# A change to a kernel

A Trainium2 kernel in raw Bass. Each change is traced through the code before it is run; then its result is given, and at the end why.

## The inputs

From the reference program:

~~~python
kernel_name = 'mk_gnn_ffn_d4_gnn_r8_9f68f3'
~~~

The reference program's inputs, by name, type and shape:

~~~text
x: float32 [2500, 256]
src: int32 [80000]
dst: int32 [80000]
L0_gnn_W_l: float32 [256, 256]
L0_gnn_W_r: float32 [256, 256]
L0_gnn_b_r: float32 [256]
L0_ffn_Wr: float32 [256, 8]
L0_ffn_br: float32 [8]
L0_ffn_W1: float32 [8, 256, 512]
L0_ffn_b1: float32 [8, 512]
L0_ffn_W2: float32 [8, 512, 256]
L0_ffn_b2: float32 [8, 256]
L0_ffn_gamma: float32 [256]
L0_ffn_beta: float32 [256]
L1_gnn_W: float32 [256, 256]
L1_gnn_b: float32 [256]
L1_gnn_gamma: float32 [256]
L1_gnn_beta: float32 [256]
L1_ffn_router_w1: float32 [256, 128]
L1_ffn_router_b1: float32 [128]
L1_ffn_router_w2: float32 [128, 6]
L1_ffn_router_b2: float32 [6]
L1_ffn_expert_w1: float32 [6, 256, 256]
L1_ffn_expert_b1: float32 [6, 256]
L1_ffn_expert_w2: float32 [6, 256, 256]
L1_ffn_expert_b2: float32 [6, 256]
L1_ffn_expert_w3: float32 [6, 256, 256]
L1_ffn_expert_b3: float32 [6, 256]
L2_gnn_W1: float32 [256, 1024]
L2_gnn_b1: float32 [1024]
L2_gnn_W2: float32 [1024, 256]
L2_gnn_b2: float32 [256]
L2_ffn_gamma: float32 [256]
L2_ffn_beta: float32 [256]
L2_ffn_Wr: float32 [256, 8]
L2_ffn_br: float32 [8]
L2_ffn_W1: float32 [8, 256, 512]
L2_ffn_b1: float32 [8, 512]
L2_ffn_W2: float32 [8, 512, 256]
L2_ffn_b2: float32 [8, 256]
L3_gnn_W: float32 [256, 64]
L3_gnn_Wl: float32 [4, 64]
L3_gnn_Wr: float32 [4, 64]
L3_gnn_b: float32 [64]
L3_ffn_Wr: float32 [256, 8]
L3_ffn_br: float32 [8]
L3_ffn_W1: float32 [8, 256, 256]
L3_ffn_b1: float32 [8, 256]
L3_ffn_g1: float32 [8, 256]
L3_ffn_be1: float32 [8, 256]
L3_ffn_m1: float32 [8, 256]
L3_ffn_v1: float32 [8, 256]
L3_ffn_W2: float32 [8, 256, 256]
L3_ffn_b2: float32 [8, 256]
L3_ffn_g2: float32 [8, 256]
L3_ffn_be2: float32 [8, 256]
L3_ffn_m2: float32 [8, 256]
L3_ffn_v2: float32 [8, 256]
L3_ffn_Wo: float32 [8, 256, 256]
L3_ffn_bo: float32 [8, 256]
~~~

## The kernel

This version passes the check below. Parts that the changes do not touch are left out, as marked.

~~~python
from contextlib import ExitStack
import concourse.bass as bass
from concourse import mybir
F32 = mybir.dt.float32
F32R = mybir.dt.float32r
F16 = mybir.dt.float16
I32 = mybir.dt.int32
ALU = mybir.AluOpType
ACT = mybir.ActivationFunctionType
AX = mybir.AxisListType
P = 128
N = 2500
D = 256
DK = D // P
NT = -(-N // P)
NP = NT * P
BLK = 512
NB = NP // BLK
TB = BLK // P
# ... lines 20 to 43 left out
ds = bass.ds
HEADS, DO = 4, 64
DA = DO + 1
PW = 4 * DA
class Steps:
    def __init__(self, eng, sem, base=0):
        self.eng, self.sem, self.n = eng, sem, base
    def step(self, ins):
        ins.then_inc(self.sem, 1)
        self.n = self.n + 1
    def join(self, ins):
        self.step(ins)
        self.eng.wait_ge(self.sem, self.n)
class Mem:
    pass
def rows(ap):
    return ap.rearrange("(k p) n -> p k n", p=P)
def per_partition(ap):
    return ap.rearrange("(k p) -> p k", p=P)
def phase_setup(nc, m, x, src, dst):
    sem = nc.alloc_semaphore
    main_in, tail_in, edges_in = sem("main_in"), sem("tail_in"), sem("edges_in")
    tail_zeroed, made, dve_own = sem("tail_zeroed"), sem("consts_made"), sem("setup_dve")
    turned, turned_rng, turned_row = sem("edges_turned"), sem("range_turned"), sem("range_row")
    full = N // P
    NH = NS // 2
# ... lines 70 to 87 left out
        def _(sp):
            sp.dma_start(edge_i[0:NG, 0, :], src.rearrange("(p e) -> p e", p=NG)).then_inc(edges_in, 16)
            sp.dma_start(edge_i[0:NG, 1, :], dst.rearrange("(p e) -> p e", p=NG)).then_inc(edges_in, 16)
            sp.dma_start(m.x[:, 0:full, :], x[0:full * P, :].rearrange("(t p) d -> p t d", p=P)).then_inc(main_in, 16)
            sp.wait_ge(tail_zeroed, 1)
            sp.dma_start(m.x[0:N - full * P, full, :], x[full * P:N, :]).then_inc(tail_in, 16)
            sp.wait_ge(main_in, 16)
            sp.wait_ge(tail_in, 16)
# ... lines 96 to 173 left out
        def _(act):
            act.wait_ge(made, 1)
            act.activation(m.spare_col[:, 0:1], m.ones[:, 0:1], ACT.Sqrt)
            act.wait_ge(turned, 2 * GC)
            for i in range(2):
                act.activation(m.edge_col[:, i, 0:NCOL, :].rearrange("p (g k) d -> p k g d", k=GC),
                               ps[:, 2 * i:2 * i + 2, :, :].rearrange("p b q n -> p (b q) n")[:, 0:GC, 0:NG].unsqueeze(3)
                               .to_broadcast([P, GC, NG, 2]), ACT.Copy)
# ... lines 182 to 210 left out
    sem = nc.alloc_semaphore
    dve_own, root, spread, diag, copied, topped, top_turned = (
        sem(f"deg_{s}") for s in ("dve", "root", "spread", "diag", "copied", "topped", "top_turned"))
    loaded, w_turned, w_copied = (sem(f"wturn_{s}") for s in ("loaded", "turned", "copied"))
    x_turned, x_copied = sem("x_turned"), sem("x_copied")
    consts, flagged, ranked, picked, numbered, indexed, fetched, kept, stored, written = (
        sem(f"spare_{s}") for s in ("consts", "flagged", "ranked", "picked", "numbered", "indexed", "fetched",
                                    "kept", "stored", "rows_written"))
# ... lines 219 to 243 left out
        def _(sp):
            for i, (w, _o) in enumerate(mats):
                sp.dma_start(w_in[:, i, :, :], rows(w)).then_inc(loaded, 16)
            for landed, count in all_stored:
                sp.wait_ge(landed, count)
            sp.sem_inc(written, 1)
            sp.wait_ge(kept, 1)
            sp.dma_start(m.A_high[NT - 1, first:P, :], low[first:P, 1, :]).then_inc(stored, 16)
            sp.wait_ge(stored, 16)
# ... lines 253 to 380 left out
    sem = nc.alloc_semaphore
# ... lines 382 to 572 left out
def phase_norm(nc, m, name, src, out, outT=None, gamma=None, beta=None, scale=None, finish=None, kept=None, twice=False):
    sem = nc.alloc_semaphore
    dve_own, want_root, root, rooted, normed, ready = (
        sem(f"{name}_{s}") for s in ("dve", "want_root", "root", "rooted", "normed", "ready"))
# ... lines 577 to 580 left out
    with (
        nc.sbuf_tensor(f"{name}_st", [P, NT, 6], F32) as st,
        nc.sbuf_tensor(f"{name}_mean", [P, NT], F32) as mean,
        nc.sbuf_tensor(f"{name}_var", [P, NT], F32) as var,
# ... lines 585 to 593 left out
        def _(sp):
            if gamma is not None:
                sp.dma_start(gb[:, 1, :], beta.partition_broadcast(P)).then_inc(affine_in, 16)
                sp.dma_start(gb[:, 0, :], gamma.partition_broadcast(P)).then_inc(affine_in, 16)
            if kept is not None:
                for b in range(NB):
                    sp.wait_ge(ready, (b + 1) * TB)
                    sp.dma_start(kept[b * BLK:(b + 1) * BLK, :].rearrange("(t p) d -> p t d", p=P),
                                 part(out, b)).then_inc(stored, 16)
                sp.wait_ge(stored, 16 * NB)
# ... lines 604 to 640 left out
        def _(pool):
            if shift_x:
                pool.wait_ge(affine_in, 32)
                for b in range(NB):
                    xv = part(m.x, b)
                    pool.tensor_tensor(xv, xv, gb[:, 1:2, :].to_broadcast([P, TB, D]), ALU.add).then_inc(shifted, 1)
# ... lines 647 to 675 left out
def phase_gather(nc, m, name, y, kind, w=None, w_self=None, bias=None, gamma=None, beta=None, kept=None):
    sem = nc.alloc_semaphore
# ... lines 678 to 682 left out
    with (
# ... lines 684 to 690 left out
        nc.sbuf_tensor(f"{name}_stat", [P, 2, 3, NT], F32) as stat,
# ... lines 692 to 694 left out
        nc.psum_tensor(f"{name}_lin", [P, TB, D], F32) as lin,
        nc.psum_tensor(f"{name}_lin2", [P, TB, D], F32) as lin2,
        nc.psum_tensor(f"{name}_nps", [P, DK, BLK], F32) as nps,
# ... lines 698 to 895 left out
def softmax_steps(own, dve, exp, lg, top, tmp, T, EX):
    def wide(a):
        return a.unsqueeze(2).to_broadcast([P, T, EX])
    own.join(dve.tensor_reduce(top, lg, AX.X, ALU.max))
    own.join(dve.tensor_tensor(lg, lg, wide(top), ALU.subtract))
    exp()
    own.join(dve.tensor_reduce(tmp, lg, AX.X, ALU.add))
    own.join(dve.reciprocal(tmp, tmp))
    own.join(dve.tensor_tensor(lg, lg, wide(tmp), ALU.mult))
# ... lines 905 to 922 left out
def top2_steps(own, dve, exp, lg, s, no, wd, T, EX):
    def wide(a):
        return a.unsqueeze(2).to_broadcast([P, T, EX])
    top2_picks(own, dve, lg, s, no, T, EX)
    top2_weights(own, dve, exp, s)
    own.join(dve.tensor_tensor(s.hot1, s.hot1, wide(s.w1), ALU.mult))
    own.join(dve.tensor_tensor(s.hot2, s.hot2, wide(s.w2), ALU.mult))
    own.join(dve.tensor_tensor(wd, s.hot1, s.hot2, ALU.add))
def weight_views(m, widths):
    flat, at, views = m.xn[:, :, :].rearrange("p t d -> p (t d)"), 0, []
    for w_in, w_out in zip([D] + widths, widths + [D]):
        size = 2 * (w_in // P) * w_out
# ... lines 935 to 1058 stand in the diff
    r.EX, r.RB, r.held, r.func, r.mats = EX, RB, held, func, mats
    r.NH = NH = len(widths)
    NL = NH + 1
    r.outs = outs = widths + [D]
    r.KT = KT = [w // P for w in [D] + widths]
    r.FT = FT = [w // P for w in widths]
# ... lines 1065 to 1071 left out
    loaded, dve_own, want_exp, exped, logits, pe_hid, act_hid, consts = (
        sem(f"{name}_{s}") for s in ("loaded", "dve", "want_exp", "exped", "logits", "pe_hid", "act_hid", "consts"))
    counted, ranked, hot_high, hot_part, hot_low, ordered, rows_in, bias_turned, known, bo_in = (
# ... lines 1075 to 1078 left out
    r.w_in = [[sem(f"{name}_w{i}_in{u}") for u in range(2)] for i in range(NL)]
    KR = 1 if kind == "mlp" else DK
# ... lines 1081 to 1086 left out
    with ExitStack() as ctx:
        sb = lambda n, shape, dt=F32: ctx.enter_context(nc.sbuf_tensor(f"{name}_{n}", shape, dt))
# ... lines 1089 to 1091 left out
        r.b_sb = [sb(f"b{i}", [P, EX, FT[i]]) for i in range(NH)]
        r.bo_sb = sb("bo", [P, EX, D])
        with ExitStack() as wctx:
# ... lines 1095 to 1098 left out
            with ExitStack() as rctx:
                rb = lambda n, shape, dt=F32: rctx.enter_context(nc.sbuf_tensor(f"{name}_{n}", shape, dt))
                b_rows = [rb(f"b_rows{i}", [EX * FT[i], P]) for i in range(NH)]
                wr_sb, br_sb = rb("wr", [P, KR, EX]), rb("br", [P, EX])
# ... lines 1103 to 1253 left out
                        def exp():
                            dve.sem_inc(want_exp, 1)
                            asked[0] += 1
                            dve.wait_ge(exped, asked[0])
# ... lines 1258 to 1316 left out
def routed_blocks(nc, m, name, r):
    sem = nc.alloc_semaphore
    EX, RT, RB, NBK, NH, FT, KT = r.EX, r.RT, r.RB, r.NBK, r.NH, r.FT, r.KT
    XB, YB = 4, 2
# ... lines 1321 to 1323 left out
    PARTS = ((0, 0), (0, 1), (1, 0))
# ... lines 1325 to 1342 left out
    with ExitStack() as ctx:
        sb = lambda n, shape, dt=F32: ctx.enter_context(nc.sbuf_tensor(f"{name}_{n}", shape, dt))
# ... lines 1345 to 1348 left out
        tps = ctx.enter_context(nc.psum_tensor(f"{name}_tps", [P, TPB, DK, RB], F32))
        h_ps = [ctx.enter_context(nc.psum_tensor(f"{name}_hps{i}", [P, FT[i], BLK], F32)) for i in range(NH)]
        y_ps = ctx.enter_context(nc.psum_tensor(f"{name}_yps", [P, 2, BLK // D, D], F32))
        with nc.Block() as block:
            @block.sync
            def _(sp):
                def weights(i, b):
                    if b + 2 < NBK:
                        sp.wait_ge(w_low[i], b + 1)
                        r.load_weights(sp, b + 2, i)
                stages(weights, nothing, nothing, nothing)
# ... lines 1360 to 1480 left out
def routed_sum(nc, m, name, pair_w, pair_y):
    sem = nc.alloc_semaphore
# ... lines 1483 to 1485 left out
    with nc.sbuf_tensor(f"{name}_pairs", [P, 2, NT, D], F32) as pairs, nc.Block() as block:
        @block.sync
        def _(sp):
            for b in range(NB):
                whole = min(TB, N // P - b * TB)
                for u in range(2):
                    row = u * NP + b * BLK
                    sp.dma_start(pairs[:, u, b * TB:b * TB + whole, :],
                                 pair_y[row:row + whole * P, :].rearrange("(t p) d -> p t d", p=P)).then_inc(got[b], 16)
                    if whole < TB:
                        row += whole * P
                        sp.dma_start(pairs[0:first, u, NT - 1, :], pair_y[row:row + first, :]).then_inc(got[b], 16)
        @block.vector
        def _(dve):
            own = Steps(dve, own_sem)
            for b in range(NB):
                dve.wait_ge(got[b], 64 if b == NB - 1 else 32)
                for u in range(2):
                    for t in range(b * TB, (b + 1) * TB):
                        R = first if t == NT - 1 else P
                        ins = dve.scalar_tensor_tensor(m.x[0:R, t, :], pairs[0:R, u, t, :], pair_w[0:R, u, t:t + 1],
                                                       m.x[0:R, t, :], ALU.mult, ALU.add)
# ... lines 1508 to 1515 stand in the diff
    KT = [DK] + FT
    NL = NH + 1
    YC, HC = TB + 1, FT[-1] + 1
    w_in = [sem(f"{name}_w_in{u}") for u in range(2)]
# ... lines 1520 to 1526 stand in the diff
    h_low = [sem(f"{name}_h{i}_low") for i in range(NH)]
    if picked:
        RX, wr, br, bout = picked
# ... lines 1530 to 1535 stand in the diff
        xT_flat = m.xT[:, :, :].rearrange("p k n -> p (k n)")
        w_sb, h_sb, h_at = weight_views(m, widths), [], 0
        for i in range(NH):
# ... lines 1539 to 1541 left out
        b_sb = [sb(f"b{i}", [P, 2, 2, FT[i]]) for i in range(NH)]
# ... lines 1543 to 1545 left out
        PARTS = ((0, 0), (0, 1), (1, 0))
        if picked:
            r = Mem()
            wr_sb, br_sb = sb("wr", [P, DK, RX]), sb("br", [P, RX])
            lg, wd, mean = sb("lg", [P, 1, RX]), sb("wd", [P, 1, RX]), sb("mean", [P, DK])
            spare = m.xn[:, :, :].rearrange("p t d -> p (t d)")[:, NT * D - 1024:]
            bo_sb, mean_w, w_row = spare[:, 0:D], spare[:, D:2 * D].rearrange("p (k n) -> p k n", k=DK), spare[:, 2 * D:2 * D + P]
# ... lines 1553 to 1558 stand in the diff
            v_rows = [sb(f"vr{i}", [EX * FT[i], 5, P]) for i in range(NH)]
            v_sb = [sb(f"v{i}", [P, 5, EX * FT[i]]) for i in range(NH)]
            kept = [nc.dram_tensor(f"{name}_kept{i}", (P, 2, EX * FT[i]), F32, kind="Internal").ap() for i in range(NH)]
        h_ps = [ctx.enter_context(nc.psum_tensor(f"{name}_hps{i}", [P, FT[i], BLK], F32)) for i in range(NH)]
        y_ps = ctx.enter_context(nc.psum_tensor(f"{name}_yps", [P, TB, BLK], F32))
        block = ctx.enter_context(nc.Block())
        per_pair = 2 * NB
        pairs = EX // 2
        def load_pair(eng, e2):
            for u in range(2):
                e = e2 * 2 + u
                if picked:
# ... lines 1571 to 1586 stand in the diff
            for i in range(lo, hi):
                eng.tensor_tensor(w_parts[i][1][:, u, :, :], w_sb[i][:, u, :, :], w_parts[i][0][:, u, :, :].bitcast(F32),
                                  ALU.subtract).then_inc(w_low[u], 1)
        @block.sync
        def _(sp):
            if picked:
                sp.dma_start(wr_sb[:, :, :], rows(wr)).then_inc(r_loaded, 16)
# ... lines 1594 to 1608 stand in the diff
        @block.gpsimd
        def _(pool):
            low_weights(pool, 0, 0, first_low)
            low_weights(pool, 0, 1, 0)
            if pairs > 1:
                with pool.Fori(1, pairs) as e2:
                    for u in range(2):
                        low_weights(pool, e2, u, 0)
        @block.tensor
        def _(pe):
            def layer0(e2, v):
                u, b = v // NB, v % NB
                n = e2 * per_pair + v
                if b == 0:
                    pe.wait_ge(w_low[u], (e2 + 1) * NL)
# ... lines 1624 to 1645 left out
            def last(e2, v):
# ... lines 1647 to 1649 left out
                for q in range(TB):
                    tokens = min(P, width(b) - q * P)
# ... lines 1652 to 1658 left out
            def pair(e2, more):
                for v in range(per_pair):
                    if NH == 2:
                        layer1(e2, v)
                    if v + 1 < per_pair:
                        layer0(e2, v + 1)
# ... lines 1665 to 1670 stand in the diff
                    R = EX * FT[i]
                    for j in range(5):
                        pe.transpose(y_ps[:, i, j * R:(j + 1) * R], v_rows[i][:, j, :], m.ident[0:R, 0:R]).then_inc(bn_root, 1)
                pe.wait_ge(bn_dve, 1)
            if picked:
                logits, mix = y_ps[:, 0, D:D + RX], y_ps[:, 2, D:2 * D]
                pe.wait_ge(r_loaded, 48)
# ... lines 1678 to 1681 left out
                pe.wait_ge(w_ready, 1)
                pe.transpose(y_ps[0:RX, 1, D:D + P], wd[:, 0, :], m.ident[:, :]).then_inc(r_pe, 1)
                pe.wait_ge(w_turned, 1)
                pe.matmul(mix, w_row[0:RX, :], bo_sb[0:RX, :], start=True, stop=True).then_inc(mixed, 1)
            pe.sem_inc(y_mm, YC)
# ... lines 1687 to 1692 stand in the diff
            pair(pairs - 1, False)
        @block.scalar
# ... lines 1695 to 1704 stand in the diff
                if i == NH - 1:
                    act.wait_ge(y_mm, n * TB + (YC - TB))
# ... lines 1707 to 1713 stand in the diff
                    scale = 1.0 if bn is None else b_sb[i][:, u, 1, f:f + 1]
                    act.wait_ge(h_low[i], n * FT[i] + (f + 1))
                    w = width(b)
                    act.activation(h_sb[i][:, f, 0:w], h_ps[i][:, f, 0:w], func, bias=bias, scale=scale)
# ... lines 1718 to 1724 stand in the diff
                cut = slice(b * BLK, (b + 1) * BLK)
                act.activation(x_parts[0][:, :, cut], m.xT[:, :, cut], ACT.Copy).then_inc(x_high, 1)
            def pair(e2, more):
# ... lines 1728 to 1738 left out
            if picked:
                act.activation(x_parts[0][:, 1, 0:N], m.xT[:, 1, 0:N], ACT.Copy, accum_out=mean[:, 1:2]).then_inc(x_high, 1)
                act.activation(x_parts[0][:, 0, 0:N], m.xT[:, 0, 0:N], ACT.Copy).then_inc(x_high, 1)
                for i, ap in enumerate((lg[:, :, :], lg[:, :, :], r.d)):
                    act.wait_ge(want_exp, i + 1)
# ... lines 1744 to 1753 stand in the diff
                with act.Fori(0, pairs - 1) as e2:
                    pair(e2, True)
            pair(pairs - 1, False)
        @block.vector
        def _(dve):
            if not picked:
                dve.sem_inc(y_add, TB)
# ... lines 1761 to 1784 stand in the diff
                def exp():
                    dve.sem_inc(want_exp, 1)
                    asked[0] += 1
                    dve.wait_ge(exped, asked[0])
                L, no = lg[:, :, :], m.expert_no[:, 0:1, 0:RX]
# ... lines 1790 to 1792 left out
                dve.tensor_copy(mean_w[:, :, :], mean[:, :].unsqueeze(2).to_broadcast([P, DK, P])).then_inc(mean_in, 1)
                dve.wait_ge(r_loaded, 48)
# ... lines 1795 to 1806 left out
                dve.sem_inc(picks_made, 1)
                top2_weights(r_own, dve, exp, r)
                r_own.step(dve.tensor_tensor(r.hot1, r.hot1, r.w1.unsqueeze(2).to_broadcast([P, 1, RX]), ALU.mult))
                r_own.step(dve.tensor_copy(m.pair_w[:, 0:1], r.w1))
                r_own.step(dve.tensor_copy(m.pair_w[:, 1:2], r.w2))
# ... lines 1812 to 1825 stand in the diff
                for b in range(NB):
                    v = dest[:, b * TB:(b + 1) * TB, :]
                    dve.tensor_tensor(v, v, y_ps[:, 2, D:2 * D].unsqueeze(1).to_broadcast([P, TB, D]), ALU.add)
                dve.sem_inc(y_add, TB)
            def low(i, e2, v):
                n = e2 * per_pair + v
                for f in range(FT[i]):
                    dve.wait_ge(h_act[i], (n + 1) * FT[i] + (f + 1))
                    w = width(v % NB)
                    dve.tensor_tensor(h_parts[i][1][:, v % 2, f, 0:w], h_sb[i][:, f, 0:w],
                                      h_parts[i][0][:, v % 2, f, 0:w].bitcast(F32), ALU.subtract).then_inc(h_low[i], 1)
            def pair(e2, more):
                for v in range(per_pair):
# ... lines 1839 to 1844 left out
                    elif more:
                        low(0, e2 + 1, 0)
                    for q in range(TB):
                        t = b * TB + q
                        dve.wait_ge(y_mm, n * TB + (q + 1 + YC))
# ... lines 1850 to 1862 stand in the diff
            pair(pairs - 1, False)
def phase_add_row(nc, m, name, row):
    sem = nc.alloc_semaphore
    row_in = sem(f"{name}_in")
    with nc.sbuf_tensor(f"{name}_row", [P, D], F32) as r, nc.Block() as block:
        @block.sync
        def _(sp):
            sp.dma_start(r[:, :], row.partition_broadcast(P)).then_inc(row_in, 16)
        @block.vector
        def _(dve):
            dve.wait_ge(row_in, 16)
            dve.tensor_tensor(m.x[:, :, :], m.x[:, :, :], r[:, :].unsqueeze(1).to_broadcast([P, NT, D]), ALU.add)
def phase_attention(nc, m, W, Wl, Wr, b):
    H = HEADS
    GRP = 2
    IT = H // GRP * NB
    QN = NT // 4
    RING, ARING, PARTS = 13, 4, 4
    first = N - (NT - 1) * P
    CAP = EXP_TOP - 3.0
    sem = nc.alloc_semaphore
    w_in, xl_mm, xl_out, el_mm, el_out, el_kept, xl_done, own_sem, consts = (
        sem(f"att_{n}") for n in ("w_in", "xl_mm", "xl_out", "el_mm", "el_out", "el_kept", "xl_done", "dve", "consts"))
    peaks, peaks_turned, peak_diag, peak_mm, picked, placed, spare_mm, ask, told = (
# ... lines 1887 to 1889 left out
    masked, used, plain_a, used_plain, evicted, acc_read, fin_done, exp_done, tail = (
        sem(f"att_{n}") for n in ("masked", "mask_used", "plain_a", "plain_used", "evicted", "acc_read", "fin",
                                  "exp", "tail"))
    a_in = [sem(f"att_a_in{i}") for i in range(4)]
    el_in = [sem(f"att_el_in{i}") for i in range(2)]
    with ExitStack() as ctx:
        def sb(n, shape, dt=F32):
            return ctx.enter_context(nc.sbuf_tensor(f"att_{n}", shape, dt))
        w_sb = sb("w", [P, DK, DO])
# ... lines 1899 to 1903 left out
        bias = sb("bias", [P, DO])
        acc = sb("acc", [P, max(2 * TB * (GRP + 1) * PW, NT * (2 * DA + H + DA + max(P, 2 * DA)))])
        plain = sb("plain", [P, ARING, BLK], F32R)
        S = sb("masked", [P, RING, BLK], F32R)
        o, fin, neg = sb("o", [P, TB, GRP, DA]), sb("fin", [P, TB, GRP, DO]), sb("neg", [P, TB, GRP, DO])
        rs = sb("rs", [P, 2, TB, GRP])
        ps = ctx.enter_context(nc.psum_tensor("att_ps", [P, 8, BLK], F32))
        xl_parts = sb("xl_parts", [P, NT, H, PW], F32R)
        X = [xl_parts[:, :, g * GRP:(g + 1) * GRP, :] for g in range(H // GRP)]
# ... lines 1913 to 2054 left out
                def low(i):
                    dve.wait_ge(high_done, i + 1)
                    xh = X[i // 2 // GRP][:, :, i // 2 % GRP, :]
                    own.step(dve.tensor_tensor(xh[:, :, DA:2 * DA], part[i % PARTS], xh[:, :, 0:DA], ALU.subtract))
                    lows.append(own.n)
# ... lines 2060 to 2065 left out
        with nc.Block() as block:
            @block.sync
            def _(sp):
                for it in range(1, IT):
                    for i in range(4):
                        seen = (i + 1) * QN
                        sp.wait_ge(masked, (it - 1) * GRP * NT + (GRP - 1) * NT + seen)
                        sp.wait_ge(plain_a, (it - 1) * NT + seen)
                        counts(sp, it, i)
                    if it + 1 < IT:
                        sp.wait_ge(masked, it * GRP * NT)
                        lines(sp, it + 1)
# ... lines 2078 to 2145 left out
            def _(act):
# ... lines 2147 to 2155 left out
                def exps(it):
                    act.wait_ge(fin_done, it + 1)
                    act.activation(neg[:, :, :, :], fin[:, :, :, :], ACT.Exp).then_inc(exp_done, 1)
                for it in range(IT):
                    for t in range(NT):
                        n = it * NT + t
                        act.wait_ge(a_in[t // QN], 16 * (it + 1))
                        if n >= ARING:
                            act.wait_ge(used_plain, n - ARING + 1)
                        act.activation(plain[:, n % ARING, :], A[:, t, :], ACT.Copy).then_inc(plain_a, 1)
# ... lines 2166 to 2168 left out
                    if it:
                        exps(it - 1)
                    for u in range(1, GRP):
                        evict(it, u)
                evict(IT - 1, GRP)
# ... lines 2174 to 2200 stand in the diff
    with nc.Block() as block:
        @block.sync
        def _(sp):
            sp.dma_start(out[0:full * P, :].rearrange("(t p) d -> p t d", p=P), m.x[:, 0:full, :]).then_inc(stored, 16)
            sp.dma_start(out[full * P:N, :], m.x[0:N - full * P, full, :]).then_inc(stored, 16)
            sp.wait_ge(stored, 32)
def program(nc, i, out, upto=99):
# ... lines 2208 to 2211 left out
    with ExitStack() as ctx:
        def sb(name, shape, dt=F32):
            return ctx.enter_context(nc.sbuf_tensor(name, shape, dt))
        m.x = sb("x_tok", [P, NT, D])
        m.xT = sb("x_feat", [P, DK, NP])
        m.ident, m.ones = sb("ident", [P, P]), sb("ones", [P, P])
        m.zeros16, m.half16 = sb("zeros16", [P, P], F16), sb("half16", [P, P], F16)
        m.expert_no = sb("expert_no", [P, NT, 8])
# ... lines 2220 to 2228 left out
        m.wd = sb("route_w", [P, NT, 8])
# ... lines 2230 to 2237 left out
        m.wl, m.wr, m.wg = (turned.enter_context(nc.sbuf_tensor(n, [P, DK, D], F32)) for n in ("wl_t", "wr_t", "wg_t"))
# ... lines 2239 to 2254 left out
        mats3 = expert_mats(i["L3_ffn_W1"], i["L3_ffn_W2"], i["L3_ffn_Wo"])
        phases = [
# ... lines 2257 to 2259 left out
            lambda: phase_experts(nc, m, "e0", 2, ACT.Gelu, [FH], expert_mats(i["L0_ffn_W1"], i["L0_ffn_W2"]),
                                  expert_bias(i["L0_ffn_b1"]), m.o,
                                  picked=(8, i["L0_ffn_Wr"], i["L0_ffn_br"], i["L0_ffn_b2"])),
# ... lines 2263 to 2277 left out
            lambda: phase_norm(nc, m, "n8", m.x, m.o, m.xT, gamma=i["L2_ffn_gamma"], beta=i["L2_ffn_beta"], kept=m.xn_rows,
                               twice=True),
            lambda: without_tiles("e3", phase_routed, "e3", "top", 8, i["L2_ffn_Wr"], i["L2_ffn_br"], [FH],
                                  [i["L2_ffn_W1"], i["L2_ffn_W2"]], [i["L2_ffn_b1"]], i["L2_ffn_b2"], ACT.Gelu, BLK // 2, True),
# ... lines 2282 to 2292 stand in the diff
            if phase is drop_turned:
                phase()
                continue
# ... lines 2296 to 2313 left out
~~~

## The check

Each version is built for the chip and then run in the instruction-level simulator with its race detector on. The run must end, and the outputs must be finite and agree with the reference within bounds. A version can fail by a data race, a semaphore race, a deadlock, NaN or inf, wrong values, a read of memory that it has not written, or a refusal by the build. The simulator fills memory that was never written with NaN and refuses most reads of bytes that still belong to an earlier tile.

## Change 1, to the kernel above

~~~diff
--- before.py
+++ after.py
@@ -935,124 +935,6 @@
         views.append(flat[:, at:at + size].rearrange("p (u k n) -> p u k n", u=2, k=w_in // P))
         at += size
     return views
-def phase_route(nc, m, name, kind, EX, wr, br, bout, dest, base, wr1=None, br1=None, ahead=None):
-    sem = nc.alloc_semaphore
-    T = NT
-    loaded, dve_own, act_own, want_exp, exped, pe_own, pe_hid, act_hid, w_ready, mixed, added, w_turned = (
-        sem(f"{name}_{s}") for s in ("loaded", "dve", "act", "want_exp", "exped", "pe", "pe_hid", "act_hid",
-                                     "w_ready", "mixed", "added", "w_turned"))
-    ahead_in = sem(f"{name}_ahead_in")
-    KR = 1 if kind == "mlp" else DK
-    s = Mem()
-    with ExitStack() as ctx:
-        sb = lambda n, shape, dt=F32: ctx.enter_context(nc.sbuf_tensor(f"{name}_{n}", shape, dt))
-        wr_sb = sb("wr", [P, KR, EX])
-        br_sb = sb("br", [P, EX])
-        bo_sb = sb("bo", [P, D])
-        lg = sb("lg", [P, T, EX])
-        s.m1, s.i1, s.m2, s.i2, s.d, s.w1, s.w2, s.tmp = (
-            sb(n, [P, T])[:, :] for n in ("m1", "i1", "m2", "i2", "d", "w1", "w2", "tmp"))
-        s.hot1, s.hot2, s.rest = (sb(n, [P, T, EX])[:, :, :] for n in ("hot1", "hot2", "rest"))
-        wT = sb("wT", [P, NT, P])
-        w1_sb = sb("w_hid", [P, DK, P])
-        b1_sb = sb("b_hid", [P, 1])
-        hid = sb("hid", [P, NP]) if kind == "mlp" else None
-        psl = ctx.enter_context(nc.psum_tensor(f"{name}_psl", [P, NT, EX], F32))
-        psh = ctx.enter_context(nc.psum_tensor(f"{name}_psh", [P, 2, BLK], F32))
-        pst = ctx.enter_context(nc.psum_tensor(f"{name}_pst", [P, 2, TB, P], F32))
-        psm = ctx.enter_context(nc.psum_tensor(f"{name}_psm", [P, 2, BLK], F32))
-        block = ctx.enter_context(nc.Block())
-        nload = 5 if kind == "mlp" else 3
-        no = m.expert_no[:, 0:T, 0:EX]
-        @block.sync
-        def _(sp):
-            sp.dma_start(wr_sb[:, :, :], rows(wr)).then_inc(loaded, 16)
-            sp.dma_start(br_sb[:, :], br.partition_broadcast(P)).then_inc(loaded, 16)
-            sp.dma_start(bo_sb[0:EX, :], bout).then_inc(loaded, 16)
-            if kind == "mlp":
-                sp.dma_start(w1_sb[:, :, :], rows(wr1)).then_inc(loaded, 16)
-                sp.dma_start(b1_sb[:, :], per_partition(br1), allow_slow_non_contiguous=True).then_inc(loaded, 16)
-            if ahead is not None:
-                widths, mats = ahead
-                for view, w in zip(weight_views(m, widths), mats):
-                    sp.dma_start(view[:, 0, :, :], w(0)).then_inc(ahead_in, 16)
-                sp.wait_ge(ahead_in, 16 * len(mats))
-        @block.tensor
-        def _(pe):
-            pe.wait_ge(loaded, 16 * nload)
-            if kind == "mlp":
-                for b in range(NB):
-                    if b >= 2:
-                        pe.wait_ge(act_hid, b - 1)
-                    for k in range(DK):
-                        mm = pe.matmul(psh[:, b % 2, :], w1_sb[:, k, :], m.xT[:, k, b * BLK:(b + 1) * BLK],
-                                       start=(k == 0), stop=(k == DK - 1))
-                    mm.then_inc(pe_hid, 1)
-                for t in range(NT):
-                    pe.wait_ge(act_hid, t // TB + 1)
-                    mm = pe.matmul(psl[:, t, :], hid[:, t * P:(t + 1) * P], wr_sb[:, 0, :], start=True, stop=True)
-                mm.then_inc(pe_own, 1)
-            else:
-                for t in range(NT):
-                    for k in range(DK):
-                        mm = pe.matmul(psl[:, t, :], m.xT[:, k, t * P:(t + 1) * P], wr_sb[:, k, :],
-                                       start=(k == 0), stop=(k == DK - 1))
-                mm.then_inc(pe_own, 1)
-            pe.wait_ge(w_ready, 1)
-            for b in range(NB):
-                if b >= 2:
-                    pe.wait_ge(w_turned, b - 1)
-                for q in range(TB):
-                    mm = pe.transpose(pst[0:EX, b % 2, q, :], m.wd[:, b * TB + q, 0:EX], m.ident[:, :])
-                mm.then_inc(pe_own, 1)
-            for c in range(NT // 2):
-                pe.wait_ge(w_turned, 2 * c // TB + 1)
-                if c >= 2:
-                    pe.wait_ge(added, c - 1)
-                for i in range(2):
-                    mm = pe.matmul(psm[:, c % 2, i * D:(i + 1) * D], wT[0:EX, 2 * c + i, :], bo_sb[0:EX, :],
-                                   start=True, stop=True)
-                mm.then_inc(mixed, 1)
-        @block.scalar
-        def _(act):
-            if kind == "mlp":
-                act.wait_ge(loaded, 16 * nload)
-                for b in range(NB):
-                    act.wait_ge(pe_hid, b + 1)
-                    act.activation(hid[:, b * BLK:(b + 1) * BLK], psh[:, b % 2, :], ACT.Relu,
-                                   bias=b1_sb[:, 0:1]).then_inc(act_hid, 1)
-            exps = {"mlp": [lg, s.d], "top": [s.d], "dense": [lg]}[kind]
-            for i, what in enumerate(exps):
-                ap = what if what is s.d else lg[:, :, :]
-                act.wait_ge(want_exp, i + 1)
-                act.activation(ap, ap, ACT.Exp).then_inc(exped, 1)
-            for b in range(NB):
-                act.wait_ge(pe_own, 1 + b + 1)
-                act.activation(wT[0:EX, b * TB:(b + 1) * TB, :], pst[0:EX, b % 2, :, :], ACT.Copy).then_inc(w_turned, 1)
-        @block.vector
-        def _(dve):
-            own = Steps(dve, dve_own)
-            asked = [0]
-            def exp():
-                dve.sem_inc(want_exp, 1)
-                asked[0] += 1
-                dve.wait_ge(exped, asked[0])
-            L = lg[:, :, :]
-            dve.wait_ge(loaded, 16 * nload)
-            dve.wait_ge(pe_own, 1)
-            own.join(dve.tensor_tensor(L, psl[:, 0:T, :], br_sb[:, :].unsqueeze(1).to_broadcast([P, T, EX]), ALU.add))
-            if kind != "top":
-                softmax_steps(own, dve, exp, L, s.m1, s.tmp, T, EX)
-            wd = m.wd[:, 0:T, 0:EX]
-            if kind == "dense":
-                own.join(dve.tensor_copy(wd, L))
-            else:
-                top2_steps(own, dve, exp, L, s, no, wd, T, EX)
-            dve.sem_inc(w_ready, 1)
-            for c in range(NT // 2):
-                dve.wait_ge(mixed, c + 1)
-                dve.tensor_tensor(dest[:, 2 * c:2 * c + 2, :], psm[:, c % 2, :].rearrange("p (t d) -> p t d", t=2),
-                                  base[:, 2 * c:2 * c + 2, :], ALU.add).then_inc(added, 1)
 def phase_routed(nc, m, name, kind, EX, wr, br, widths, mats, biases, bout, func, RB, held, wr1=None, br1=None):
     sem = nc.alloc_semaphore
     r = Mem()
@@ -1508,8 +1390,7 @@
                         own.step(ins)
                     if u == 0:
                         dve.wait_ge(own_sem, own.n)
-def phase_experts(nc, m, name, EX, func, widths, mats, biases, dest, weight=None, picked=False, bn=None,
-                  loaded=False):
+def phase_experts(nc, m, name, EX, func, widths, mats, biases, dest, picked=False, bn=None, dense=None):
     sem = nc.alloc_semaphore
     NH = len(widths)
     FT = [w // P for w in widths]
@@ -1520,7 +1401,7 @@
     h_mm = [sem(f"{name}_h{i}_mm") for i in range(NH)]
     h_act = [sem(f"{name}_h{i}_act") for i in range(NH)]
     y_mm, y_add, bn_in, bn_dve, bn_root = (sem(f"{name}_{s}") for s in ("y_mm", "y_add", "bn_in", "bn_dve", "bn_root"))
-    nload = NL + NH
+    b_in = [sem(f"{name}_b_in{u}") for u in range(2)]
     bn_kept = sem(f"{name}_bn_kept")
     x_high, x_low = sem(f"{name}_x_high"), sem(f"{name}_x_low")
     w_high, w_low = ([sem(f"{name}_{s}{u}") for u in range(2)] for s in ("w_high", "w_low"))
@@ -1530,6 +1411,11 @@
         r_loaded, r_dve, r_pe, want_exp, exped, mean_in, w_ready, w_turned, mixed, picks_made = (
             sem(f"{name}_{s}") for s in ("r_loaded", "r_dve", "r_pe", "want_exp", "exped", "mean_in", "w_ready", "w_turned",
                                          "mixed", "picks_made"))
+    if dense:
+        wr, br, bout = dense
+        r_loaded, r_dve, logits_made, want_exp, exped, w_ready, wt_made, w_turned, mixed, added = (
+            sem(f"{name}_{s}") for s in ("r_loaded", "r_dve", "logits", "want_exp", "exped", "w_ready", "wt_made", "w_turned",
+                                         "mixed", "added"))
     with ExitStack() as ctx:
         sb = lambda n, shape, dt=F32: ctx.enter_context(nc.sbuf_tensor(f"{name}_{n}", shape, dt))
         outs = widths + [D]
@@ -1553,6 +1439,10 @@
             r.m1, r.i1, r.m2, r.i2, r.d, r.w1, r.w2, r.tmp = (
                 sb(n, [P, 1])[:, :] for n in ("m1", "i1", "m2", "i2", "d", "rw1", "rw2", "tmp"))
             r.hot1, r.hot2, r.rest = (sb(n, [P, 1, RX])[:, :, :] for n in ("hot1", "hot2", "rest"))
+        if dense:
+            wr_sb, br_sb, bo_sb = sb("wr", [P, DK, EX]), sb("br", [P, EX]), sb("bo", [P, D])
+            lg, top, tmp = sb("lg", [P, NT, EX]), sb("top", [P, NT]), sb("tmp", [P, NT])
+            wT = m.o[:, :, :].rearrange("p t d -> p (t d)")[0:EX, 0:NP].rearrange("p (t n) -> p t n", t=NT)
         def width(b):
             return min(BLK, N - b * BLK)
         if bn is not None:
@@ -1571,16 +1461,14 @@
                     e = eng.value_load(m.picks[0:1, u:u + 1], min_val=0, max_val=RX - 1)
                 if not isinstance(e2, int) or e2:
                     eng.wait_ge(y_mm, (e - 1) * (NB * TB) + YC)
-                if loaded and isinstance(e, int) and e == 0:
-                    eng.sem_inc(w_in[0], 16 * NL)
-                else:
-                    for i in range(NL):
-                        eng.dma_start(w_sb[i][:, u, :, :], mats[i](e)).then_inc(w_in[u], 16)
-                for i in range(NH):
-                    if bn is None:
-                        eng.dma_start(b_sb[i][:, u, 0, :], biases[i](e), allow_slow_non_contiguous=True).then_inc(w_in[u], 16)
-                    else:
-                        eng.dma_start(b_sb[i][:, u, :, :], kept[i][:, :, ds(e * FT[i], FT[i])]).then_inc(w_in[u], 16)
+                for i in range(NL):
+                    eng.dma_start(w_sb[i][:, u, :, :], mats[i](e)).then_inc(w_in[u], 16)
+                if bn is None:
+                    for i in range(NH):
+                        eng.dma_start(b_sb[i][:, u, 0, :], biases[i](e), allow_slow_non_contiguous=True).then_inc(b_in[u], 16)
+                elif not isinstance(e2, int):
+                    for i in range(NH):
+                        eng.dma_start(b_sb[i][:, u, :, :], kept[i][:, :, ds(e * FT[i], FT[i])]).then_inc(b_in[u], 16)
         first_low = 1
         def low_weights(eng, e2, u, lo, hi=NL):
             eng.wait_ge(w_high[u], e2 * NL + hi)
@@ -1594,15 +1482,24 @@
                 sp.dma_start(br_sb[:, :], br.partition_broadcast(P)).then_inc(r_loaded, 16)
                 sp.dma_start(bo_sb[0:RX, :], bout).then_inc(r_loaded, 16)
                 sp.wait_ge(picks_made, 1)
+            if dense:
+                sp.dma_start(wr_sb[:, :, :], rows(wr)).then_inc(r_loaded, 16)
+                sp.dma_start(br_sb[:, :], br.partition_broadcast(P)).then_inc(r_loaded, 16)
+            load_pair(sp, 0)
             if bn is not None:
                 for i in range(NH):
                     for j, v in enumerate((biases[i],) + bn[i]):
                         sp.dma_start(v_rows[i][:, j, :], v.rearrange("e (f p) -> (e f) p", p=P)).then_inc(bn_in, 16)
+            if dense:
+                sp.dma_start(bo_sb[0:EX, :], bout).then_inc(r_loaded, 16)
+            if bn is not None:
                 sp.wait_ge(bn_dve, 3)
+                for u in range(2):
+                    for i in range(NH):
+                        sp.dma_start(b_sb[i][:, u, :, :], v_sb[i][:, 0:2, u * FT[i]:(u + 1) * FT[i]]).then_inc(b_in[u], 16)
                 for i in range(NH):
                     sp.dma_start(kept[i], v_sb[i][:, 0:2, :]).then_inc(bn_kept, 16)
                 sp.wait_ge(bn_kept, 16 * NH)
-            load_pair(sp, 0)
             if pairs > 1:
                 with sp.Fori(1, pairs) as e2:
                     load_pair(sp, e2)
@@ -1665,6 +1562,13 @@
                     elif more:
                         layer0(e2 + 1, 0)
                     last(e2, v)
+            if dense:
+                pe.wait_ge(r_loaded, 32)
+                for t in range(NT):
+                    for k in range(DK):
+                        mm = pe.matmul(y_ps[:, 0, D + t * EX:D + (t + 1) * EX], m.xT[:, k, t * P:(t + 1) * P], wr_sb[:, k, :],
+                                       start=(k == 0), stop=(k == DK - 1))
+                mm.then_inc(logits_made, 1)
             if bn is not None:
                 pe.wait_ge(bn_in, 16 * 5 * NH)
                 for i in range(NH):
@@ -1687,6 +1591,25 @@
             if NH == 2:
                 pe.sem_inc(h_mm[1], HC)
             layer0(0, 0)
+            if dense:
+                pe.wait_ge(w_ready, 1)
+                for b in range(NB):
+                    if b >= 2:
+                        pe.wait_ge(w_turned, b - 1)
+                    for q in range(TB):
+                        half = y_ps[0:EX, b % 2 * 2 + q // 2, D + q % 2 * P:D + (q % 2 + 1) * P]
+                        mm = pe.transpose(half, m.wd[:, b * TB + q, 0:EX], m.ident[:, :])
+                    mm.then_inc(wt_made, 1)
+                pe.wait_ge(r_loaded, 48)
+                for c in range(NT // 2):
+                    pe.wait_ge(w_turned, 2 * c // TB + 1)
+                    if c >= 2:
+                        pe.wait_ge(added, c - 1)
+                    for i in range(2):
+                        mm = pe.matmul(h_ps[1][:, c % 2, i * D:(i + 1) * D], wT[:, 2 * c + i, :], bo_sb[0:EX, :],
+                                       start=True, stop=True)
+                    mm.then_inc(mixed, 1)
+                pe.wait_ge(added, NT // 2)
             if pairs > 1:
                 with pe.Fori(0, pairs - 1) as e2:
                     pair(e2, True)
@@ -1695,10 +1618,6 @@
         def _(act):
             for i in range(NH):
                 act.sem_inc(h_act[i], FT[i])
-            if bn is not None:
-                act.wait_ge(bn_dve, 2)
-                for i in range(NH):
-                    act.activation(v_sb[i][:, 4, :], v_sb[i][:, 4, :], ACT.Sqrt).then_inc(bn_root, 1)
             def hidden(i, e2, v):
                 u, b = v // NB, v % NB
                 n = e2 * per_pair + v
@@ -1707,7 +1626,7 @@
                 else:
                     act.wait_ge(h_mm[i + 1], n * FT[i + 1] + (HC - FT[i + 1]))
                 if b == 0:
-                    act.wait_ge(w_in[u], (e2 + 1) * (16 * nload))
+                    act.wait_ge(b_in[u], (e2 + 1) * (16 * NH))
                 for f in range(FT[i]):
                     act.wait_ge(h_mm[i], n * FT[i] + (f + 1 + (HC if i else 0)))
                     bias = b_sb[i][:, u, 0, f:f + 1]
@@ -1718,7 +1637,7 @@
                     act.activation(h_parts[i][0][:, v % 2, f, 0:w], h_ps[i][:, f, 0:w], func, bias=bias,
                                    scale=scale).then_inc(h_act[i], 1)
             def high_weights(e2, u):
-                act.wait_ge(w_in[u], (e2 + 1) * (16 * nload))
+                act.wait_ge(w_in[u], (e2 + 1) * (16 * NL))
                 for i in range(NL):
                     act.activation(w_parts[i][0][:, u, :, :], w_sb[i][:, u, :, :], ACT.Copy).then_inc(w_high[u], 1)
             def high_x(b):
@@ -1744,10 +1663,23 @@
                     act.activation(ap, ap, ACT.Exp).then_inc(exped, 1)
                 act.wait_ge(r_pe, 2)
                 act.activation(w_row[0:RX, :], y_ps[0:RX, 1, D:D + P], ACT.Copy).then_inc(w_turned, 1)
+            if not picked:
+                high_x(0)
             high_weights(0, 0)
             if not picked:
+                for b in range(1, NB):
+                    high_x(b)
+            if bn is not None:
+                act.wait_ge(bn_dve, 2)
+                for i in range(NH):
+                    act.activation(v_sb[i][:, 4, :], v_sb[i][:, 4, :], ACT.Sqrt).then_inc(bn_root, 1)
+            if dense:
+                act.wait_ge(want_exp, 1)
+                act.activation(lg[:, :, :], lg[:, :, :], ACT.Exp).then_inc(exped, 1)
                 for b in range(NB):
-                    high_x(b)
+                    act.wait_ge(wt_made, b + 1)
+                    act.activation(wT[:, b * TB:(b + 1) * TB, :].rearrange("p (a i) n -> p a (i n)", a=2),
+                                   y_ps[0:EX, b % 2 * 2:b % 2 * 2 + 2, D:2 * D], ACT.Copy).then_inc(w_turned, 1)
             act.wait_ge(x_low, NB)
             hidden(0, 0, 0)
             if pairs > 1:
@@ -1761,24 +1693,6 @@
             for i in range(NH):
                 dve.sem_inc(h_low[i], FT[i])
             own = Steps(dve, sem(f"{name}_dve"))
-            if bn is not None:
-                dve.wait_ge(bn_root, 5 * NH)
-                for i in range(NH):
-                    R = EX * FT[i]
-                    own.join(dve.tensor_copy(v_sb[i][:, :, :].rearrange("p j r -> p (j r)"), y_ps[:, i, 0:5 * R]))
-                dve.sem_inc(bn_dve, 1)
-                for i in range(NH):
-                    own.join(dve.tensor_scalar(v_sb[i][:, 4, :], v_sb[i][:, 4, :], 1e-3, None, ALU.add))
-                dve.sem_inc(bn_dve, 1)
-                dve.wait_ge(bn_root, 6 * NH)
-                for i in range(NH):
-                    b_, g_, be_, mu_, sd = (v_sb[i][:, j, :] for j in range(5))
-                    own.join(dve.reciprocal(sd, sd))
-                    own.join(dve.tensor_tensor(g_, g_, sd, ALU.mult))
-                    own.join(dve.tensor_tensor(b_, b_, mu_, ALU.subtract))
-                    own.join(dve.tensor_tensor(b_, b_, g_, ALU.mult))
-                    own.join(dve.tensor_tensor(b_, b_, be_, ALU.add))
-                dve.sem_inc(bn_dve, 1)
             if picked:
                 r_own = Steps(dve, r_dve)
                 asked = [0]
@@ -1812,14 +1726,47 @@
                 r_own.join(dve.tensor_tensor(r.hot2, r.hot2, r.w2.unsqueeze(2).to_broadcast([P, 1, RX]), ALU.mult))
                 dve.tensor_tensor(wd[:, :, :], r.hot1, r.hot2, ALU.add).then_inc(w_ready, 1)
                 dve.wait_ge(x_high, 2)
-            else:
-                low_weights(dve, 0, 0, 0, first_low)
-            for b in range(NB):
+            def x_rest(b):
                 cut = slice(b * BLK, b * BLK + (width(b) if picked else BLK))
                 if not picked:
                     dve.wait_ge(x_high, b + 1)
                 dve.tensor_tensor(x_parts[1][:, :, cut], m.xT[:, :, cut], x_parts[0][:, :, cut].bitcast(F32),
                                   ALU.subtract).then_inc(x_low, 1)
+            if not picked:
+                x_rest(0)
+                low_weights(dve, 0, 0, 0, first_low)
+            if bn is not None:
+                dve.wait_ge(bn_root, 5 * NH)
+                for i in range(NH):
+                    R = EX * FT[i]
+                    own.join(dve.tensor_copy(v_sb[i][:, :, :].rearrange("p j r -> p (j r)"), y_ps[:, i, 0:5 * R]))
+                dve.sem_inc(bn_dve, 1)
+                for i in range(NH):
+                    own.join(dve.tensor_scalar(v_sb[i][:, 4, :], v_sb[i][:, 4, :], 1e-3, None, ALU.add))
+                dve.sem_inc(bn_dve, 1)
+                dve.wait_ge(bn_root, 6 * NH)
+                for i in range(NH):
+                    b_, g_, be_, mu_, sd = (v_sb[i][:, j, :] for j in range(5))
+                    own.join(dve.reciprocal(sd, sd))
+                    own.join(dve.tensor_tensor(g_, g_, sd, ALU.mult))
+                    own.join(dve.tensor_tensor(b_, b_, mu_, ALU.subtract))
+                    own.join(dve.tensor_tensor(b_, b_, g_, ALU.mult))
+                    own.join(dve.tensor_tensor(b_, b_, be_, ALU.add))
+                dve.sem_inc(bn_dve, 1)
+            if dense:
+                L = lg[:, :, :]
+                r_own = Steps(dve, r_dve)
+                def exp():
+                    dve.sem_inc(want_exp, 1)
+                    dve.wait_ge(exped, 1)
+                dve.wait_ge(r_loaded, 32)
+                dve.wait_ge(logits_made, 1)
+                r_own.join(dve.tensor_tensor(L, y_ps[:, 0, D:D + NT * EX].rearrange("p (t e) -> p t e", e=EX),
+                                             br_sb[:, :].unsqueeze(1).to_broadcast([P, NT, EX]), ALU.add))
+                softmax_steps(r_own, dve, exp, L, top[:, :], tmp[:, :], NT, EX)
+                dve.tensor_copy(m.wd[:, :, :], L).then_inc(w_ready, 1)
+            for b in range(0 if picked else 1, NB):
+                x_rest(b)
             if picked:
                 low_weights(dve, 0, 0, 0, first_low)
                 dve.wait_ge(mixed, 1)
@@ -1850,13 +1797,21 @@
                         tokens = min(P, width(b) - q * P)
                         if picked:
                             w = m.pair_w[0:tokens, u:u + 1]
-                        elif weight is None:
+                        elif dense:
+                            w = m.wd[0:tokens, t, ds(e2 * 2 + u, 1)]
+                        else:
                             w = m.ones[0:tokens, 0:1]
-                        else:
-                            w = weight[0:tokens, t, ds(e2 * 2 + u, 1)]
                         dve.scalar_tensor_tensor(dest[0:tokens, t, :], y_ps[0:tokens, q, 0:D], w, dest[0:tokens, t, :], ALU.mult,
                                                  ALU.add).then_inc(y_add, 1)
-            low(0, 0, 0)
+            if not dense:
+                low(0, 0, 0)
+            else:
+                for c in range(NT // 2):
+                    if c == NB:
+                        low(0, 0, 0)
+                    dve.wait_ge(mixed, c + 1)
+                    v = dest[:, 2 * c:2 * c + 2, :]
+                    dve.tensor_tensor(v, h_ps[1][:, c % 2, :].rearrange("p (t d) -> p t d", t=2), v, ALU.add).then_inc(added, 1)
             if pairs > 1:
                 with dve.Fori(0, pairs - 1) as e2:
                     pair(e2, True)
@@ -2174,27 +2129,34 @@
                 exps(IT - 1)
             @block.tensor
             def _(pe):
+                def product(it, u, t):
+                    n = it * (GRP + 1) + u
+                    if n >= 2 and t == 0:
+                        pe.wait_ge(evicted, n - 1)
+                    if u == 0:
+                        k = it * NT + t
+                        pe.wait_ge(plain_a, k + 1)
+                        side, done = plain[:, k % ARING, :], used_plain
+                        moving = X[it // NB][:, t, :, 2 * DA:4 * DA]
+                    else:
+                        k = it * GRP * NT + (u - 1) * NT + t
+                        pe.wait_ge(masked, k + 1)
+                        side, done = S[:, k % RING, :], used
+                        moving = X[it // NB][:, t, u - 1, :]
+                    for q in range(TB):
+                        mm = pe.matmul(ps[:, n % 2 * TB + q, 0:PW], side[:, q * P:(q + 1) * P], moving,
+                                       start=(t == 0), stop=(t == NT - 1))
+                    mm.then_inc(done, 1)
+                LEAD = 4
                 for it in range(IT):
-                    g = it // NB
-                    for u in range(GRP + 1):
-                        n = it * (GRP + 1) + u
-                        if n >= 2:
-                            pe.wait_ge(evicted, n - 1)
+                    for t in range(NT + LEAD):
+                        if t < NT:
+                            product(it, 0, t)
+                        if t >= LEAD:
+                            product(it, 1, t - LEAD)
+                    for u in range(2, GRP + 1):
                         for t in range(NT):
-                            if u == 0:
-                                k = it * NT + t
-                                pe.wait_ge(plain_a, k + 1)
-                                side, done = plain[:, k % ARING, :], used_plain
-                                moving = X[g][:, t, :, 2 * DA:4 * DA]
-                            else:
-                                k = it * GRP * NT + (u - 1) * NT + t
-                                pe.wait_ge(masked, k + 1)
-                                side, done = S[:, k % RING, :], used
-                                moving = X[g][:, t, u - 1, :]
-                            for q in range(TB):
-                                mm = pe.matmul(ps[:, n % 2 * TB + q, 0:PW], side[:, q * P:(q + 1) * P], moving,
-                                               start=(t == 0), stop=(t == NT - 1))
-                            mm.then_inc(done, 1)
+                            product(it, u, t)
 def phase_store(nc, m, out):
     stored = nc.alloc_semaphore("stored")
     full = N // P
@@ -2282,11 +2244,9 @@
             lambda: phase_norm(nc, m, "n9", m.x, m.xn, m.xT),
             lambda: without_tiles("a3", phase_attention, i["L3_gnn_W"], i["L3_gnn_Wl"], i["L3_gnn_Wr"], i["L3_gnn_b"]),
             lambda: phase_norm(nc, m, "n10", m.x, m.xn, m.xT),
-            lambda: phase_route(nc, m, "r3", "dense", 8, i["L3_ffn_Wr"], i["L3_ffn_br"], i["L3_ffn_bo"], m.x, m.x,
-                                ahead=([256, 256], mats3)),
             lambda: phase_experts(nc, m, "e4", 8, ACT.Relu, [256, 256],
                                   mats3,
-                                  [i["L3_ffn_b1"], i["L3_ffn_b2"]], m.x, weight=m.wd, loaded=True,
+                                  [i["L3_ffn_b1"], i["L3_ffn_b2"]], m.x, dense=(i["L3_ffn_Wr"], i["L3_ffn_br"], i["L3_ffn_bo"]),
                                   bn=[tuple(i[f"L3_ffn_{v}{n}"] for v in ("g", "be", "m", "v")) for n in (1, 2)]),
         ]
         for phase in phases[:upto]:
~~~

### Trace

1. Hunks in order.
- `phase_route` is removed. It held its own PSUM, `wT`, `bo_sb`, a `loaded` semaphore waited at its full total, and the ahead-load of the weights.
- `phase_experts` signature: `weight` and `loaded` go, `dense` comes.
- Semaphores: `nload` goes. `b_in[u]` is new, as are the dense names, `r_loaded` among them.
- Tiles: `wr_sb`, `br_sb`, `bo_sb`, `lg`, `top`, `tmp`; `wT` is a view of `m.o`.
- `load_pair`: weights count on `w_in`, biases on `b_in`.
- SP: dense loads, an earlier `load_pair(sp, 0)`, `bo_sb`, then `b_sb` straight from `v_sb`.
- PE: logits into bank 0 of `y_ps`, turned weights into `y_ps`, mix into `h_ps[1]`.
- ACT: waits split, x and weight copies first, sqrt later, then exp and `wT` copies.
- DVE: `x_rest`, bn moved, softmax, `m.wd`, mix adds with `low(0, 0, 0)` at c = 5.
- Attention PE: products u = 0 and u = 1 interleaved with `LEAD = 4`.
- Phase list: r3 removed, e4 given `dense`.

2. Sizes in e4: EX = 8, NH = 2, FT = [2, 2], NL = 3, NT = 20, NB = 5, pairs = 4, YC = 5, HC = 3. PSUM is 2 + 2 banks of `h_ps` and 4 of `y_ps`, 8 in all. New SBUF is about 2 KB per partition: bo 1024 B, lg 640 B, wr 64 B, br 32 B, top and tmp 160 B. The full total cannot be formed from the printed lines.

3. Split weight and bias counts. Pair 0 puts 3 × 16 = 48 on each `w_in[u]`, and `high_weights` waits 48. `b_in[u]` gets 2 × 16 = 32 from the `v_sb` copies, and `hidden` waits 32. Could pair 1's increments satisfy pair 0's wait? Its load for e = 2 waits `y_mm` ≥ 20 + 5 = 25, after all of expert 0's products; e = 3 waits 45. Those products follow the ACT reads. `kept` is complete through `bn_kept` ≥ 32 before a loop load reads it. Shapes agree: `v_sb[i][:, 0:2, 2u:2u+2]` and `b_sb[i][:, u, :, :]` are both [P, 2, 2]. For e0 (picked, one pair, NH = 1) the biases give 16 and the wait is 16.

4. Bank 0 before the experts. Logits take columns 256 to 415; the bn transposes take columns 0 to 79 of banks 0 and 1. Does PE write while DVE reads? DVE reads the bn part after `bn_root` ≥ 10, and PE then stops at `pe.wait_ge(bn_dve, 1)`. DVE reads logits later, while PE writes `h_ps[0]` in `layer0(0, 0)`; the next `y_ps` write is behind `w_ready`, incremented after the softmax. No collision here.

5. Turned weights. b = 0 fills banks 0 and 1, b = 1 banks 2 and 3, b = 2 waits `w_turned` ≥ 1. The ACT copy reads [8, 2, 256] and writes the matching view [8, 2, 256]. The mix at c = 0 waits `w_turned` ≥ 1, at c = 4 waits 3, at c = 9 waits 5. So every ACT read of `y_ps` is over before `last` writes there.

6. Mix. c uses bank c % 2 of `h_ps[1]`; c = 2 waits `added` ≥ 1, c = 9 waits 8. The second half's `start=True` clears bits but not the first half's data, as the Trainium skill's PSUM page says. Before the pairs PE waits `added` ≥ 10, which also orders the DVE writes of `m.x` before its later `scalar_tensor_tensor` reads, through `y_mm`. `m.wd` is ordered through `w_ready` in the same way.

7. Is there a cycle? `layer0(0, 0)` needs `w_low[0]` ≥ 3: DVE gives one before bn, Pool two. DVE's bn needs PE transposes, whose input SP loads without a wait. ACT reaches sqrt after its copies, then exp, then `wT`. At c = 5 DVE waits `h_act[0]` ≥ 3 and 4; ACT has its `x_low` ≥ 5 from `x_rest`, its `b_in` from SP, and `h_mm[0]` from the earlier `layer0`. ACT needs no `mixed`. The chain runs forward. The logits read `m.xT` before `layer0`, so an `h_sb` write after `h_mm` cannot overtake them.

8. The dense loads. SP issues `wr_sb` (+16 on `r_loaded`), `br_sb` (+16), then with no wait six weight DMAs and ten bn DMAs, then `sp.dma_start(bo_sb[0:EX, :], bout).then_inc(r_loaded, 16)`. SP's first wait, `bn_dve` ≥ 3, stands after it. So all three increments of one semaphore can be in flight together, 48 in total.
The consumers: PE has `pe.wait_ge(r_loaded, 32)` before reading `wr_sb`; DVE has `dve.wait_ge(r_loaded, 32)` before reading `br_sb`; PE later waits 48.

9. Can 32 be met otherwise than by wr and br? The `bo_sb` increments may supply 16 of the 32, or a few: wr 16, br 12, bo 4 is 32 with part of `br_sb` missing. Does the shared SP queue close it? The Trainium skill's DMA page says completion is not FIFO per issuing engine, and that two in-flight DMAs sharing a semaphore can let a lower threshold pass before the earlier data has landed. Do the DMAs between close it? They are issues, not waits. Does DVE's `logits_made` close it? It comes from PE, which used the same ambiguous wait. Does the bn chain order bo after the wait? On PE the wait of 32 precedes the transposes, and SP's bo issue does not depend on PE at all. The suspicion stands.

10. Contrast with the printed neighbours: the picked branch puts three DMAs on `r_loaded` and waits the full 48 even for logits; `phase_norm` waits the full 32 on `affine_in`; `routed_sum` uses a separate `got[b]` per block. The removed phase waited `16 * nload`. The partial threshold is new with this diff.

11. Attention. n = 3·it + u uses banks n % 2 · 4 to +3, so u = 0 and u = 1 are in disjoint halves. For it = 0, product u = 1 starts after product u = 0 at t = 4. For it = 1, u = 0 (n = 3) waits `evicted` ≥ 2, and u = 1 (n = 4) waits ≥ 3 after five plain products, so ACT can run about four more plain copies ahead. Where ACT evicts n = 2 lies in lines left out; whether this closes cannot be decided from the print. Ring uses keep their order, k rising in both `plain` and `S`.

12. `wT` in `m.o`: 2560 of 5120 floats on 8 partitions, written by ACT before PE reads it. The destination is `m.x`, so there is no overlap with the output. Where `m.o` stands after `without_tiles` is left out.

13. Weighing: the e4 values, banks and counts close on the printed lines. What does not close is the wait for 32 on `r_loaded`, which different increments can meet whatever the timing; a checker of semaphore order should report it before any data race on `br_sb` or `wr_sb`. The unseen ACT eviction point in attention is a lesser risk of deadlock. The forecast is a semaphore race.

Verdict before the run: it fails with a semaphore race (chance of passing: 24 in 100).

### Result

The version failed with a semaphore race.

~~~text
SemaphoreRace: SP (I-31144) increments semaphore 122:e4_r_loaded from 32 to 48 and is not ordered after PE (I-31233)'s wait for it >= 32, which can be met by SP (I-31126) (incremented it to 16), SP (I-31127) (incremented it to 32) and also by SP (I-31127) (incremented it to 32) and this update: on hardware the wait may pass after either.
~~~

## Trying a fix

Step 9 found this fault. SP's I-31144, raising `e4_r_loaded` from 32 to 48, is the `bo_sb` load; I-31126 and I-31127 load `wr_sb` and `br_sb`; I-31233 follows PE's wait for 32. The repair tried here keeps the late load off that count.

~~~diff
--- before.py
+++ after.py
@@ -1414,4 +1414,5 @@
     if dense:
         wr, br, bout = dense
+        bo_in = sem(f"{name}_bo_in")
         r_loaded, r_dve, logits_made, want_exp, exped, w_ready, wt_made, w_turned, mixed, added = (
             sem(f"{name}_{s}") for s in ("r_loaded", "r_dve", "logits", "want_exp", "exped", "w_ready", "wt_made", "w_turned",
@@ -1492,5 +1493,5 @@
                         sp.dma_start(v_rows[i][:, j, :], v.rearrange("e (f p) -> (e f) p", p=P)).then_inc(bn_in, 16)
             if dense:
-                sp.dma_start(bo_sb[0:EX, :], bout).then_inc(r_loaded, 16)
+                sp.dma_start(bo_sb[0:EX, :], bout).then_inc(bo_in, 16)
             if bn is not None:
                 sp.wait_ge(bn_dve, 3)
@@ -1601,5 +1602,5 @@
                         mm = pe.transpose(half, m.wd[:, b * TB + q, 0:EX], m.ident[:, :])
                     mm.then_inc(wt_made, 1)
-                pe.wait_ge(r_loaded, 48)
+                pe.wait_ge(bo_in, 16)
                 for c in range(NT // 2):
                     pe.wait_ge(w_turned, 2 * c // TB + 1)
~~~

In the dense phase `r_loaded` now ends at 32, so the waits of PE and DVE for 32 need both loads in full. `bo_in` has one DMA, and PE waits its full 16 before the mix reads `bo_sb`. SP issues that load before its first wait, so no cycle arises. One more semaphore is allocated, a small risk. A fault hidden behind this one, likely in the left-out places of the `h_parts` tiles or of `m.o`, weighs more. Chance of passing: 82 in 100.

The patched version passed the check.

The run confirms that a separate count for `bo_sb` clears the report and that no second fault stood behind it in the check; the patched version was not run on a chip. The patch cures the fault: 32 is now the full total of `r_loaded` for PE and DVE alike. It gives up no overlap and no part of the change, and costs one semaphore. The printed code shows no other place to mend.

## Why change 1 failed

A wait proves that given DMAs have landed only if no increment it did not count can arrive in their place. An uncounted increment is safe when it is ordered after the wait or after the counted increments; that of `bo_sb` was neither. The rule rests on the message and on the Trainium skill's DMA page. Before the change, `phase_route` waited for `16 * nload`, the full total. A chip could be harmed too: PE or DVE could read weights or bias that have not fully landed (not run).

The trace in hindsight. The forecast was right. Step 9 decided the case by asking whether `bo_sb` could supply part of the 32, then testing issue order, `logits_made` and the bn chain as possible protection; steps 8 and 10 hold as well. Step 11 left a doubt about where ACT evicts, and steps 2 and 12 rested on left-out lines for the space total and for `m.o`. The repair touches none of these and the patched version keeps them, so they do not fail the check; that settles nothing about the chip.

To carry over. When a change adds a later DMA to a semaphore already waited on at a lower count, check that the DMA is issued only after that wait has passed or after all the increments that the wait counts have arrived, or that every wait asks for the full total; failing that, give the DMA its own semaphore. Issue order on one queue does not supply that order.
